# A change to a kernel

A Trainium2 kernel in Tile. Each change is traced through the code before it is run; then its result is given, and at the end why.

## The inputs

From the reference program:

~~~python
kernel_name = 'mk_cond_seq_d2_seqx_r4_11c476'
~~~

The reference program's inputs, by name, type and shape:

~~~text
x: float32 [64, 64, 256]
cond_1024: float32 [64, 256]
mask_BxSxSx11_ik0: int32 [64, 64, 64, 11]
L0_cond_W_self: float32 [256, 512]
L0_cond_b_self: float32 [256]
L0_cond_w_bias: float32 [11]
L0_cond_b_bias: float32 []
L0_cond_Wq: float32 [2, 256, 256]
L0_cond_bq: float32 [2, 256]
L0_cond_Wk: float32 [2, 256, 256]
L0_cond_bk: float32 [2, 256]
L0_cond_Wout: float32 [2, 16, 16, 256]
L0_cond_bout: float32 [2, 256]
L1_cond_Wqkv: float32 [256, 768]
L1_cond_bqkv: float32 [768]
L1_cond_Wproj: float32 [256, 256]
L1_cond_bproj: float32 [256]
L1_cond_W1: float32 [256, 1024]
L1_cond_b1: float32 [1024]
L1_cond_W2: float32 [1024, 256]
L1_cond_b2: float32 [256]
L1_cond_Wt: float32 [256, 1536]
L1_cond_bt: float32 [1536]
L1_cond_g1: float32 [256]
L1_cond_be1: float32 [256]
L1_cond_g2: float32 [256]
L1_cond_be2: float32 [256]
~~~

## The kernel

This version passes the check below.

~~~python
from contextlib import ExitStack
import concourse.bass as bass
import concourse.tile as tile
from concourse import mybir
from concourse.bass import ds, ts
from concourse.masks import make_identity
from concourse._compat import with_exitstack
F32 = mybir.dt.float32
I32 = mybir.dt.int32
AF = mybir.ActivationFunctionType
ALU = mybir.AluOpType
AX = mybir.AxisListType
PSUM = bass.MemoryType.PSUM
DRAM = bass.MemoryType.DRAM
P = 128
B, N, D = 64, 64, 256
H, HD = 16, 16
M = 20
L = 11
MLP = 1024
GB = 8
GT = GB * N
NG = B // GB
NT = GT // P
NEG = -9000000000000000.0
EPS = 1e-5
SCALE = 0.25
_COLS = [
    ("b_self", 2), ("bq0", 2), ("bq1", 2), ("bk0", 2), ("bk1", 2),
    ("bq", 2), ("bk", 2), ("bv", 2), ("bproj", 2), ("b1", 8), ("b2", 2), ("bt", 12),
    ("g1", 2), ("be1", 2), ("g2", 2), ("be2", 2),
]
COL = {}
NCOL = 0
for _n, _c in _COLS:
    COL[_n] = NCOL
    NCOL += _c
@with_exitstack
def graph_attention_then_dit_block(
    ctx: ExitStack,
    tc: tile.TileContext,
    x: bass.AP,
    x_t: bass.AP,
    cond: bass.AP,
    adj: bass.AP,
    adj_t: bass.AP,
    vecs: bass.AP,
    w_self: bass.AP,
    w_bias: bass.AP,
    b_bias: bass.AP,
    wq: bass.AP,
    wk: bass.AP,
    wout: bass.AP,
    bout: bass.AP,
    wqkv: bass.AP,
    wproj: bass.AP,
    w1: bass.AP,
    w2: bass.AP,
    wt: bass.AP,
    out: bass.AP,
):
    nc = tc.nc
    ctx.enter_context(tc.manual_schedule())
    const = ctx.enter_context(tc.tile_pool(name="const", bufs=1))
    wpool = ctx.enter_context(tc.tile_pool(name="weights", bufs=1))
    gp = ctx.enter_context(tc.tile_pool(name="group", bufs=1))
    two = ctx.enter_context(tc.tile_pool(name="two", bufs=2))
    small = ctx.enter_context(tc.tile_pool(name="small", bufs=2))
    dram = ctx.enter_context(tc.tile_pool(name="scratch", bufs=2, space=DRAM))
    ps = ctx.enter_context(tc.tile_pool(name="ps", bufs=1, space=PSUM))
    def unit(name):
        return gp.tile([P, 512], F32, tag="u", name=name, bufs=8)
    turn = [0]
    ring = [4]
    def bank(name):
        turn[0] = (turn[0] + 1) % ring[0]
        return ps.tile([P, 512], F32, tag=f"s{turn[0]}", name=name)
    def pair(which, name):
        return ps.tile([P, 2, 512], F32, tag=which, name=name)
    class Group:
        pass
    groups = [Group() for _ in range(NG)]
    def load_x(g):
        G = groups[g]
        G.x = two.tile([P, NT, D], F32, tag="x_g", name="x_g")
        nc.sync.dma_start(G.x, x[ts(g, GT), :].rearrange("(j p) f -> p j f", p=P))
    def load_xT(g):
        G = groups[g]
        G.xT = gp.tile([P, 2, GT], F32, tag="xT", name="xT")
        nc.sync.dma_start(G.xT, x_t[:, ts(g, GT)].rearrange("(c p) t -> p c t", p=P))
    def load_adj(g):
        G = groups[g]
        G.adj = []
        for src in (adj[ts(g, GT), 0 : M * L], adj_t[ts(g, GT), :]):
            a_d = two.tile([P, NT, M * L], I32, tag="a_d", name="a_d")
            nc.sync.dma_start(a_d, src.rearrange("(j p) c -> p j c", p=P))
            G.adj.append(a_d)
    def load_w(name, src, k, n, eng):
        t = wpool.tile([P, k, n], F32, tag=name, name=name)
        eng.dma_start(t, src.rearrange("(k p) n -> p k n", p=P))
        return t
    load_x(0)
    w_self_sb = load_w("w_self", w_self[0:D], 2, D, nc.scalar)
    vec = const.tile([P, NCOL], F32, name="vec")
    nc.scalar.dma_start(vec, vecs)
    cond_sb = unit("cond_sb")
    nc.sync.dma_start(cond_sb[0:B, 0:D], cond)
    w_self_q = unit("w_self_q").rearrange("p (k n) -> p k n", k=2)
    nc.sync.dma_start(w_self_q, w_self[D : 2 * D].rearrange("(k p) n -> p k n", p=P))
    load_xT(0)
    load_adj(0)
    wb = const.tile([P, L], F32, name="wb")
    nc.gpsimd.dma_start(wb, w_bias.partition_broadcast(P))
    bb = const.tile([P, 1], F32, name="bb")
    nc.gpsimd.dma_start(bb, b_bias.partition_broadcast(P))
    bout_sb = const.tile([4 * M, 2 * D], F32, name="bout_sb")
    nc.gpsimd.dma_start(bout_sb, bout.partition_broadcast(4 * M))
    wk_sb = [load_w(f"wk{d}", wk[d], 2, D, nc.scalar) for d in range(2)]
    wq_sb = [load_w(f"wq{d}", wq[d], 2, D, nc.scalar) for d in range(2)]
    wout_sb = load_w("wout", wout, 2, 2 * D, nc.scalar)
    def col(name, c):
        return vec[:, COL[name] + c : COL[name] + c + 1]
    ident = const.tile([P, P], F32, name="ident")
    make_identity(nc, ident)
    hmask = const.tile([P, 8], F32, name="hmask")
    nc.gpsimd.memset(hmask, SCALE)
    nc.gpsimd.affine_select(
        out=hmask, in_=hmask, pattern=[[-HD, 8]], compare_op=ALU.is_ge, fill=0.0, base=0, channel_multiplier=1
    )
    nc.gpsimd.affine_select(
        out=hmask, in_=hmask, pattern=[[HD, 8]], compare_op=ALU.is_ge, fill=0.0, base=HD - 1, channel_multiplier=-1
    )
    hmask4 = const.tile([P, 4], F32, name="hmask4")
    nc.gpsimd.tensor_tensor(hmask4, hmask[:, 0:4], hmask[:, 4:8], ALU.add)
    mhalf = const.tile([P, 2], F32, name="mhalf")
    nc.gpsimd.memset(mhalf, -0.5)
    vblk = const.tile([6 * M, GB, 3, 6 * HD], F32, name="vblk")
    nc.gpsimd.memset(vblk, 0.0)
    v1 = [const.tile([P, 2, 2, 8, 2, HD], F32, name=f"v1_{i}") for i in range(2)]
    for t in v1:
        nc.gpsimd.memset(t, 0.0)
    siluT = const.tile([P, 2, B], F32, name="siluT")
    qwT = const.tile([P, 2, B], F32, name="qwT")
    gate = const.tile([P, 4, B], F32, name="gate")
    amp1 = const.tile([P, 2, B], F32, name="amp1")
    off1 = const.tile([P, 2, B], F32, name="off1")
    amp2 = const.tile([P, 2, B], F32, name="amp2")
    off2 = const.tile([P, 2, B], F32, name="off2")
    def conditioning_of_self():
        pc = bank("pc")
        for c in range(2):
            nc.tensor.transpose(pc[:, ts(c, B)], cond_sb[0:B, ts(c, P)], ident[0:B, 0:B])
        condT = unit("condT")[:, 0 : 2 * B].rearrange("p (c b) -> p c b", c=2)
        nc.vector.tensor_copy(condT, pc[:, 0 : 2 * B].rearrange("p (c b) -> p c b", c=2))
        nc.scalar.activation(siluT, condT, AF.Silu)
        pq = bank("pqw")
        for c in range(2):
            for k in range(2):
                nc.tensor.matmul(
                    pq[:, ts(c, B)], w_self_q[:, k, ts(c, P)], condT[:, k, :], start=(k == 0), stop=(k == 1)
                )
        nc.vector.tensor_copy(qwT, pq[:, 0 : 2 * B].rearrange("p (c b) -> p c b", c=2))
    tp_of = {}
    def time_projection(t):
        wt_sb = unit("wt_sb").rearrange("p (k n) -> p k n", k=2)
        nc.sync.dma_start(wt_sb, wt[:, ts(t, 2 * P)].rearrange("(k p) n -> p k n", p=P))
        pt = bank("pt")
        for c in range(2):
            for k in range(2):
                nc.tensor.matmul(pt[:, ts(c, B)], wt_sb[:, k, ts(c, P)], siluT[:, k, :], start=(k == 0), stop=(k == 1))
        if t % 3 == 2:
            dst = gate[:, ts(t // 3, 2), :]
        else:
            dst = unit("tp")[:, 0 : 2 * B].rearrange("p (c b) -> p c b", c=2)
        c0 = COL["bt"] + 2 * t
        nc.vector.tensor_tensor(
            dst, pt[:, 0 : 2 * B].rearrange("p (c b) -> p c b", c=2),
            vec[:, c0 : c0 + 2].unsqueeze(2).to_broadcast([P, 2, B]), ALU.add,
        )
        tp_of[t] = dst
        if t % 3 == 1:
            amp, off, g_, be_ = ((amp1, off1, "g1", "be1"), (amp2, off2, "g2", "be2"))[t // 3]
            shift, scale = tp_of[t - 1], tp_of[t]
            for c in range(2):
                nc.vector.tensor_scalar(amp[:, c, :], scale[:, c, :], 1.0, col(g_, c), ALU.add, ALU.mult)
                nc.vector.tensor_scalar(off[:, c, :], scale[:, c, :], 1.0, col(be_, c), ALU.add, ALU.mult)
                nc.vector.tensor_tensor(off[:, c, :], off[:, c, :], shift[:, c, :], ALU.add)
    def nonzero_rows(g):
        G = groups[g]
        rs = small.tile([P, NT], F32, tag="rs", name="rs", bufs=1)
        nc.vector.tensor_reduce(rs, G.x, AX.X, ALU.add)
        nz = small.tile([P, NT], F32, tag="nz", name="nz", bufs=1)
        nc.vector.tensor_scalar(nz, rs, 0.0, None, ALU.not_equal)
        nzd = dram.tile([GT], F32, tag="nzd", name="nzd")
        nc.sync.dma_start(nzd.rearrange("(j p) -> p j", p=P), nz)
        G.nzb = gp.tile([P, GT], F32, tag="nzb", name="nzb")
        nc.sync.dma_start(G.nzb, nzd.partition_broadcast(P))
    def self_features(g, c):
        G = groups[g]
        if c == 0:
            G.sfT = two.tile([P, 2, GT], F32, tag="sfT", name="sfT")
            G.kv = gp.tile([P, 2, GB * M], F32, tag="kv", name="kv")
        tq = gp.tile([P, GT], F32, tag="tq", name="tq")
        nc.gpsimd.tensor_tensor(
            tq.rearrange("p (b n) -> p b n", n=N), G.nzb.rearrange("p (b n) -> p b n", n=N),
            qwT[:, c, ts(g, GB)].unsqueeze(2).to_broadcast([P, GB, N]), ALU.mult,
        )
        pf = bank("pf")
        for k in range(2):
            nc.tensor.matmul(pf, w_self_sb[:, k, ts(c, P)], G.xT[:, k, :], start=(k == 0), stop=(k == 1))
        nc.vector.scalar_tensor_tensor(G.sfT[:, c, :], pf, col("b_self", c), tq, ALU.add, ALU.add)
        nc.gpsimd.tensor_copy(
            G.kv[:, c, :].rearrange("p (b m) -> p b m", m=M),
            G.sfT[:, c, :].rearrange("p (b n) -> p b n", n=N)[:, :, 0:M],
        )
    def mask_step(g, i):
        G = groups[g]
        rows = NT * M
        d, what = divmod(i, 3)
        if i == 0:
            G.cnt = small.tile([P, 2 * rows], F32, tag="cnt", name="cnt", bufs=1)
            G.vb = small.tile([P, 2 * rows], F32, tag="vb", name="vb", bufs=1)
        a3 = G.adj[d].rearrange("p j (m l) -> p (j m) l", l=L) if d < 2 else None
        if d < 2 and what == 0:
            nc.vector.tensor_reduce(G.cnt[:, ts(d, rows)], a3, AX.X, ALU.add)
        elif d < 2 and what == 1:
            nc.vector.tensor_tensor(a3.bitcast(F32), a3, wb.unsqueeze(1).to_broadcast([P, rows, L]), ALU.mult)
        elif d < 2:
            nc.vector.tensor_reduce(G.vb[:, ts(d, rows)], a3.bitcast(F32), AX.X, ALU.add)
        else:
            G.keep = small.tile([P, 2, NT, M], F32, tag="keep", name="keep")
            keep_f = G.keep.rearrange("p d j m -> p (d j m)")
            nc.vector.tensor_scalar(keep_f, G.cnt, 0.0, None, ALU.is_gt)
            G.term = small.tile([P, 2, NT, M], F32, tag="term", name="term")
            term_f = G.term.rearrange("p d j m -> p (d j m)")
            nc.vector.tensor_scalar(term_f, keep_f, -1.0, -NEG, ALU.add, ALU.mult)
            nc.vector.scalar_tensor_tensor(term_f, G.vb, bb, term_f, ALU.add, ALU.add)
    def graph_v(g, h2):
        G = groups[g]
        if h2 == 0:
            G.vd = dram.tile([GB * M, 2 * D], F32, tag="vd", name="vd")
        pv = bank("pv")
        for k in range(2):
            nc.tensor.matmul(
                pv[0 : 4 * M, :], G.kv[:, k, ts(h2, 4 * M)], wout_sb[:, k, :], start=(k == 0), stop=(k == 1)
            )
        v_sb = small.tile([4 * M, 2 * D], F32, tag="v_sb", name="v_sb", bufs=1)
        nc.vector.tensor_tensor(v_sb, pv[0 : 4 * M, :], bout_sb, ALU.add)
        nc.sync.dma_start(G.vd[ts(h2, 4 * M), :], v_sb)
    def graph_v_spread(g):
        src = groups[g].vd.rearrange("(b m) (d f) -> d m b f", m=M, d=2)
        for r in range(3):
            n = (6 if r == 0 else 5) * HD
            first = 0 if r == 0 else (6 + 5 * (r - 1)) * HD
            for d in range(2):
                nc.sync.dma_start(vblk[ds((2 * r + d) * M, M), :, r, 0:n], src[d][:, :, ds(first, n)])
    def graph_k(g, d):
        G = groups[g]
        if d == 0:
            G.kT = gp.tile([P, NT, 2, 2, 2 * M], F32, tag="kT", name="kT")
        pk = bank("pk")
        for c in range(2):
            for k in range(2):
                nc.tensor.matmul(
                    pk[:, ts(c, GB * M)], wk_sb[d][:, k, ts(c, P)], G.kv[:, k, :], start=(k == 0), stop=(k == 1)
                )
        for c in range(2):
            nc.scalar.activation(
                G.kT[:, :, d, c, :], pk[:, ts(c, GB * M)].rearrange("p (j r) -> p j r", j=NT), AF.Identity,
                bias=col(f"bk{d}", c),
            )
    def graph_q(g, d, c):
        G = groups[g]
        if d == 0 and c == 0:
            G.qT = gp.tile([P, 2, 2, GT], F32, tag="qT", name="qT")
        pq = bank("pqT")
        for k in range(2):
            nc.tensor.matmul(pq, wq_sb[d][:, k, ts(c, P)], G.sfT[:, k, :], start=(k == 0), stop=(k == 1))
        nc.scalar.activation(G.qT[:, d, c, :], pq, AF.Identity, bias=col(f"bq{d}", c))
    class Tile:
        pass
    def graph_keys(g, j):
        G = groups[g]
        G.kblk = getattr(G, "kblk", {})
        kblk = G.kblk[j] = two.tile([P, 2, 2, 2, 4 * M], F32, tag="kblk", name="kblk")
        nc.gpsimd.tensor_tensor(
            kblk.rearrange("p d c s (h m) -> p (d c s) h m", h=4),
            G.kT[:, j].rearrange("p d c (s m) -> p (d c s) m", s=2).unsqueeze(2).to_broadcast([P, 8, 4, M]),
            hmask4.unsqueeze(1).unsqueeze(3).to_broadcast([P, 8, 4, M]), ALU.mult,
        )
    def graph_scores(g, j, which):
        G = groups[g]
        t = Tile()
        t.g, t.j = g, j
        t.pa = pair(which, "pa")
        kblk = G.kblk[j]
        for d in range(2):
            for c in range(2):
                for r in range(2):
                    for s in range(2):
                        nc.tensor.matmul(
                            t.pa[ts(s, N), r, ds((2 * d + c) * 4 * M, 4 * M)],
                            G.qT[ts(r, 64), d, c, ds(j * P + s * N, N)],
                            kblk[ts(r, 64), d, c, s, :], start=True, stop=True,
                        )
        return t
    def graph_masked(t):
        G, j = groups[t.g], t.j
        t.w = two.tile([P, H, 2, M], F32, tag="w", name="w")
        for d in range(2):
            nc.vector.tensor_tensor(
                t.w[:, :, d, :].rearrange("p (r h) m -> p r h m", r=2),
                t.pa[:, :, ts(d, 8 * M)].rearrange("p r (h m) -> p r h m", h=8),
                G.keep[:, d, j, :].unsqueeze(1).unsqueeze(1).to_broadcast([P, 2, 8, M]), ALU.mult,
            )
        nc.gpsimd.tensor_tensor(t.w, t.w, G.term[:, :, j, :].unsqueeze(1).to_broadcast([P, H, 2, M]), ALU.add)
    def graph_exp(t):
        wf = t.w.rearrange("p h d m -> p (h d) m")
        mx = small.tile([P, 2 * H], F32, tag="mx", name="mx")
        nc.vector.tensor_reduce(mx, wf, AX.X, ALU.max)
        nc.vector.tensor_tensor(wf, wf, mx.unsqueeze(2).to_broadcast([P, 2 * H, M]), ALU.subtract)
        nc.scalar.activation(wf, wf, AF.Exp)
    def graph_normal(t):
        wf = t.w.rearrange("p h d m -> p (h d) m")
        sm = small.tile([P, 2 * H], F32, tag="sm", name="sm")
        nc.vector.tensor_reduce(sm, wf, AX.X, ALU.add)
        nc.vector.reciprocal(sm, sm)
        nc.gpsimd.tensor_tensor(wf, wf, sm.unsqueeze(2).to_broadcast([P, 2 * H, M]), ALU.mult)
    def graph_turned(t):
        wT = t.wT = gp.tile([6 * M, 6, P], F32, tag="wT", name="wT")
        pa, pb = bank("pwa"), bank("pwb")
        for i in range(6):
            nh = 3 if i < 5 else 1
            nc.tensor.transpose(
                (pa if i < 4 else pb)[0 : 2 * nh * M, ts(i % 4, P)],
                t.w[:, ds(3 * i, nh)].rearrange("p h d m -> p (h d m)"), ident,
            )
        nc.scalar.copy(wT[:, 0:4, :], pa[0 : 6 * M, :].rearrange("p (i t) -> p i t", i=4))
        nc.scalar.copy(wT[:, 4, :], pb[0 : 6 * M, 0:P])
        nc.scalar.copy(wT[0 : 2 * M, 5, :], pb[0 : 2 * M, ts(1, P)])
    def graph_output(t, po):
        G, j, wT = groups[t.g], t.j, t.wT
        for c in range(2):
            nc.tensor.matmul(
                po[:, ts(c, P)], G.sfT[:, c, ts(j, P)], ident, start=(c == 0), stop=False, skip_group_check=True
            )
        for i in range(6):
            nh = 3 if i < 5 else 1
            for s in range(2):
                nc.tensor.matmul(
                    po[ts(s, N), ds(i * 3 * HD, nh * HD)], wT[0 : 2 * nh * M, i, ts(s, N)],
                    vblk[0 : 2 * nh * M, 2 * j + s, 0:nh, ts(i, HD)],
                    start=False, stop=(i == 5), skip_group_check=True,
                )
        if j == 0:
            G.x1 = two.tile([P, NT, D], F32, tag="x1", name="x1")
        nc.vector.scalar_tensor_tensor(G.x1[:, j, :], po[:, 0:D], 0.0, G.x[:, j, :], ALU.max, ALU.add)
    def norm_stats(key, xs, j):
        if j % 2 == 0:
            key.mv = getattr(key, "mv", {})
            key.mv[j // 2] = small.tile([P, 2, 2], F32, tag="mv", name="mv", bufs=3)
        st = small.tile([P, 6], F32, tag="st", name="st")
        nc.vector.bn_stats(st, xs[:, j, :])
        nc.vector.bn_aggr(key.mv[j // 2][:, j % 2, :], st)
    def norm_rstd(key, j2):
        key.rstd = small.tile([P, 2], F32, tag="rstd", name="rstd")
        nc.vector.tensor_scalar(key.rstd, key.mv[j2][:, :, 1], EPS, None, ALU.add)
        nc.gpsimd.tensor_tensor(key.rstd, key.rstd, mhalf, ALU.pow)
    def normed(key, xs, j2):
        key.xn = two.tile([P, 2, D], F32, tag="xn", name="xn")
        for i in range(2):
            nc.vector.tensor_scalar(
                key.xn[:, i, :], xs[:, 2 * j2 + i, :], key.mv[j2][:, i, 0:1], key.rstd[:, i : i + 1],
                ALU.subtract, ALU.mult,
            )
    def modulated(key, hT, j2, amp, off, g):
        pt = bank("phT")
        for c in range(2):
            for i in range(2):
                nc.tensor.transpose(pt[:, ds((2 * c + i) * P, P)], key.xn[:, i, ts(c, P)], ident)
        h4 = hT[:, :, ts(j2, 2 * P)].rearrange("p c (b n) -> p c b n", n=N)
        b4 = ds(g * GB + 4 * j2, 4)
        nc.vector.tensor_tensor(
            h4, pt.rearrange("p (c b n) -> p c b n", c=2, n=N),
            amp[:, :, b4].unsqueeze(3).to_broadcast([P, 2, 4, N]), ALU.mult,
        )
        nc.gpsimd.tensor_tensor(h4, h4, off[:, :, b4].unsqueeze(3).to_broadcast([P, 2, 4, N]), ALU.add)
    def new_hT(name):
        return gp.tile([P, 2, GT], F32, tag=name, name=name)
    def block_qk(g, i, c):
        G = groups[g]
        if i == 1 and c == 0:
            G.qk = gp.tile([P, 2, 2, GT], F32, tag="qk", name="qk")
        pp = bank("pqk")
        for k in range(2):
            nc.tensor.matmul(pp, wqkv_sb[:, k, ds(i * D + c * P, P)], G.hT[:, k, :], start=(k == 0), stop=(k == 1))
        nc.scalar.activation(G.qk[:, i, c, :], pp, AF.Identity, bias=col("bk" if i else "bq", c))
    def block_v(g, j2):
        pv = bank("pv1")
        for t in range(2):
            for k in range(2):
                nc.tensor.matmul(
                    pv[:, ts(t, D)], groups[g].hT[:, k, ts(2 * j2 + t, P)], wqkv_sb[:, k, 2 * D : 3 * D],
                    start=(k == 0), stop=(k == 1),
                )
        pv5 = pv.rearrange("p (t i r e) -> p t i r e", t=2, i=8, r=2)
        for r in range(2):
            nc.scalar.copy(v1[j2][ts(r, N), :, 0, :, r, :], pv5[0:N, :, :, r, :])
            nc.vector.tensor_copy(v1[j2][ts(r, N), :, 1, :, r, :], pv5[N:P, :, :, r, :])
    def block_keys(g, j):
        G = groups[g]
        G.kb = getattr(G, "kb", {})
        kb = G.kb[j] = two.tile([P, 2, 2, 4 * N], F32, tag="kb", name="kb")
        for c in range(2):
            nc.gpsimd.tensor_tensor(
                kb[:, c].rearrange("p s (h m) -> p s h m", h=4),
                G.qk[:, 1, c, ts(j, P)].rearrange("p (s m) -> p s m", s=2).unsqueeze(2).to_broadcast([P, 2, 4, N]),
                hmask4.unsqueeze(1).unsqueeze(3).to_broadcast([P, 2, 4, N]), ALU.mult,
            )
    def block_scores(g, j):
        G = groups[g]
        t = Tile()
        t.g, t.j = g, j
        t.pa = pair("pe", "psc")
        for c in range(2):
            for r in range(2):
                for s in range(2):
                    nc.tensor.matmul(
                        t.pa[ts(s, N), r, ts(c, 4 * N)], G.qk[ts(r, 64), 0, c, ds(j * P + s * N, N)],
                        G.kb[j][ts(r, 64), c, s, :], start=True, stop=True,
                    )
        return t
    def block_exp(t):
        pa3 = t.pa.rearrange("p r (h m) -> p (r h) m", m=N)
        mx = small.tile([P, H], F32, tag="mx1", name="mx1")
        nc.vector.tensor_reduce(mx, pa3, AX.X, ALU.max)
        t.pr = two.tile([P, H, N], F32, tag="pr", name="pr")
        nc.vector.tensor_tensor(t.pr, pa3, mx.unsqueeze(2).to_broadcast([P, H, N]), ALU.subtract)
        nc.scalar.activation(t.pr, t.pr, AF.Exp)
    def block_normal(t):
        sm = small.tile([P, H], F32, tag="sm1", name="sm1")
        nc.vector.tensor_reduce(sm, t.pr, AX.X, ALU.add)
        nc.vector.reciprocal(sm, sm)
        nc.gpsimd.tensor_tensor(t.pr, t.pr, sm.unsqueeze(2).to_broadcast([P, H, N]), ALU.mult)
    def block_turned(t):
        t.pT = gp.tile([P, 8, P], F32, tag="pT", name="pT")
        for q4 in range(2):
            pt = bank("ppT")
            for i in range(4):
                nc.tensor.transpose(
                    pt[:, ts(i, P)], t.pr[:, ts(q4 * 4 + i, 2), :].rearrange("p h m -> p (h m)"), ident
                )
            nc.scalar.copy(t.pT[:, ts(q4, 4), :], pt.rearrange("p (i t) -> p i t", i=4))
    def block_attended(t, pa):
        G, j = groups[t.g], t.j
        for c in range(2):
            for s in range(2):
                for i in range(4):
                    nc.tensor.matmul(
                        pa[ts(i, 32), ds(c * P + s * N, N)],
                        v1[j // 2][:, j % 2, s, 4 * c + i].rearrange("p r e -> p (r e)"),
                        t.pT[:, 4 * c + i, ts(s, N)], start=True, stop=True,
                        tile_position=(0, 32 * i),
                    )
        if j == 0:
            G.aoT = gp.tile([P, 2, GT], F32, tag="aoT", name="aoT")
        nc.vector.tensor_tensor(
            G.aoT[:, :, ts(j, P)], pa[:, 0 : 2 * P].rearrange("p (c t) -> p c t", c=2),
            vec[:, COL["bv"] : COL["bv"] + 2].unsqueeze(2).to_broadcast([P, 2, P]), ALU.add,
        )
    def gated(dst, py, bname, which, g, c):
        nc.vector.scalar_tensor_tensor(
            dst.rearrange("p (b n) -> p b n", n=N), py.rearrange("p (b n) -> p b n", n=N),
            col(bname, c), gate[:, 2 * which + c, ts(g, GB)].unsqueeze(2).to_broadcast([P, GB, N]),
            ALU.add, ALU.mult,
        )
    def block_proj(g, c):
        G = groups[g]
        py = bank("pproj")
        for k in range(2):
            nc.tensor.matmul(py, wproj_sb[:, k, ts(c, P)], G.aoT[:, k, :], start=(k == 0), stop=(k == 1))
        if c == 0:
            G.yT = []
        G.yT.append(unit("yT"))
        gated(G.yT[c], py, "bproj", 0, g, c)
    def residual(yT, dst, res, j2):
        pt = bank("pyT")
        for jj in range(2):
            for c in range(2):
                nc.tensor.transpose(pt[:, ds(jj * D + c * P, P)], yT[c][:, ts(2 * j2 + jj, P)], ident)
        nc.vector.tensor_tensor(
            dst[:, ts(j2, 2), :], pt.rearrange("p (j f) -> p j f", j=2), res[:, ts(j2, 2), :], ALU.add
        )
    def mlp_up(g, m, ps_of):
        G = groups[g]
        if m == 0:
            G.u = []
        pu = ps_of()
        for k in range(2):
            nc.tensor.matmul(pu, w1_sb[:, k, ts(m, P)], G.h2T[:, k, :], start=(k == 0), stop=(k == 1))
        G.u.append(unit("u"))
        nc.scalar.activation(G.u[m], pu, AF.Gelu, bias=col("b1", m))
    def mlp_down(g, c, ms):
        G = groups[g]
        for m in ms:
            if m == 0:
                G.py = ps.tile([P, 512], F32, tag="s3", name="py")
            nc.tensor.matmul(G.py, w2_sb[:, m, ts(c, P)], G.u[m], start=(m == 0), stop=(m == 7))
        if ms[-1] == 7:
            if c == 0:
                y = gp.tile([P, 2, GT], F32, tag="h2T", name="y2T")
                G.y2T = [y[:, i, :] for i in range(2)]
            gated(G.y2T[c], G.py, "b2", 1, g, c)
    def mlp_out(g, j2):
        G = groups[g]
        residual(G.y2T, G.x2, G.x2, j2)
        if j2 == 1:
            nc.sync.dma_start(out[ts(g, GT), :].rearrange("(j p) f -> p j f", p=P), G.x2)
    def none():
        pass
    def slot(g, j, before, fill, beside):
        ring[0] = 3
        turn[0] %= 3
        e_on, c_on = 0 <= g < NG, g + 1 < NG
        E = block_scores(g, j) if e_on else None
        C = graph_scores(g + 1, j, "pc") if c_on else None
        Eb, Cb = before
        fill(0)
        if j + 1 < NT:
            if e_on:
                block_keys(g, j + 1)
            if c_on:
                graph_keys(g + 1, j + 1)
        if E:
            block_exp(E)
        if C:
            graph_masked(C)
        if Eb:
            block_turned(Eb)
        fill(1)
        if Cb:
            graph_turned(Cb)
        if E:
            block_normal(E)
        beside(0)
        fill(2)
        if C:
            graph_exp(C)
        if Eb or Cb:
            pp = pair("pe", "pao")
        if Eb:
            block_attended(Eb, pp[:, 0])
        fill(3)
        if Cb:
            graph_output(Cb, pp[:, 1])
            norm_stats(groups[g + 1], groups[g + 1].x1, j - 1)
        if C:
            graph_normal(C)
        beside(1)
        fill(4)
        return E, C
    def boundary(g, before, first=False):
        Eb, Cb = before
        ring[0] = 4
        e_on, c_on, a_on, m_on = 0 <= g < NG, g + 1 < NG, g + 2 < NG, g - 2 >= 0
        G = groups[g] if e_on else None
        if c_on:
            graph_v(g + 1, 0)
            graph_v(g + 1, 1)
        if m_on:
            mlp_out(g - 2, 0)
            mlp_out(g - 2, 1)
        if c_on:
            graph_k(g + 1, 0)
            graph_k(g + 1, 1)
            graph_keys(g + 1, 0)
        if Eb:
            block_turned(Eb)
        if Cb:
            graph_turned(Cb)
        if c_on:
            graph_q(g + 1, 0, 0)
        if Eb or Cb:
            pp = pair("pe", "pao")
        if Eb:
            block_attended(Eb, pp[:, 0])
        if Cb:
            graph_output(Cb, pp[:, 1])
            norm_stats(G, G.x1, 3)
            norm_rstd(G, 1)
        if c_on:
            graph_v_spread(g + 1)
            graph_q(g + 1, 0, 1)
        if a_on:
            load_x(g + 2)
            load_adj(g + 2)
            load_xT(g + 2)
        if Eb:
            block_proj(g - 1, 0)
        if Cb:
            normed(G, G.x1, 1)
        if Eb:
            block_proj(g - 1, 1)
        if Cb:
            modulated(G, G.hT, 1, amp1, off1, g)
        if c_on:
            graph_q(g + 1, 1, 0)
        K = [Tile(), Tile()]
        if Eb:
            A = groups[g - 1]
            A.x2 = two.tile([P, NT, D], F32, tag="x2", name="x2")
            for j2 in range(2):
                residual(A.yT, A.x2, A.x1, j2)
                for i in range(2):
                    norm_stats(K[j2], A.x2, 2 * j2 + i)
                norm_rstd(K[j2], j2)
        if e_on:
            block_qk(g, 1, 0)
            block_qk(g, 1, 1)
            block_keys(g, 0)
        if Eb:
            for j2 in range(2):
                normed(K[j2], A.x2, j2)
        if e_on:
            block_qk(g, 0, 0)
        if Eb:
            A.h2T = new_hT("h2T")
            modulated(K[0], A.h2T, 0, amp2, off2, g - 1)
        if e_on:
            block_qk(g, 0, 1)
        if Eb:
            modulated(K[1], A.h2T, 1, amp2, off2, g - 1)
        if c_on:
            graph_q(g + 1, 1, 1)
    def period(g):
        m_on, a_on, e_on = g - 1 >= 0, g + 2 < NG, 0 <= g < NG
        banks = {}
        def up(m):
            if m_on:
                mlp_up(g - 1, m, lambda: bank("pu"))
        def up_pair(m, r):
            if m_on:
                if r == 0:
                    banks["p"] = pair("pc", "pu2")
                mlp_up(g - 1, m, lambda: banks["p"][:, r])
        def down(c, *ms):
            if m_on:
                mlp_down(g - 1, c, ms)
        def a_self(c):
            if a_on:
                self_features(g + 2, c)
        def vals(j2):
            if e_on:
                block_v(g, j2)
        def masks(*steps):
            if a_on:
                for i in steps:
                    mask_step(g + 2, i)
        def ln1_half():
            if g + 1 < NG:
                K = groups[g + 1]
                norm_rstd(K, 0)
                normed(K, K.x1, 0)
                K.hT = new_hT("hT")
                modulated(K, K.hT, 0, amp1, off1, g + 1)
        fills = [
            [lambda: up(0), lambda: vals(0), lambda: vals(1), lambda: up_pair(1, 0), lambda: up_pair(2, 1)],
            [lambda: up(3), lambda: down(0, 0, 1), lambda: down(0, 2), lambda: up_pair(4, 0), lambda: up_pair(5, 1)],
            [lambda: up(6), lambda: down(0, 3, 4), lambda: a_self(0), lambda: up_pair(7, 0), lambda: down(0, 5, 6, 7)],
            [lambda: down(1, 0, 1), lambda: down(1, 2, 3), lambda: a_self(1), lambda: down(1, 4, 5), lambda: (ln1_half(), down(1, 6, 7))],
        ]
        besides = [
            [lambda: nonzero_rows(g + 2) if a_on else None, lambda: masks(0)],
            [lambda: masks(1), lambda: masks(2)],
            [lambda: masks(3), lambda: masks(4)],
            [lambda: masks(5, 6), none],
        ]
        before = None, None
        for j in range(NT):
            before = slot(g, j, before, lambda i: fills[j][i](), lambda i: besides[j][i]())
        return before
    conditioning_of_self()
    nonzero_rows(0)
    self_features(0, 0)
    self_features(0, 1)
    wqkv_sb = load_w("wqkv", wqkv, 2, 3 * D, nc.scalar)
    wproj_sb = load_w("wproj", wproj, 2, D, nc.scalar)
    w1_sb = load_w("w1", w1, 2, MLP, nc.scalar)
    w2_sb = load_w("w2", w2, 8, D, nc.scalar)
    for i in range(7):
        mask_step(0, i)
    load_x(1)
    load_adj(1)
    before = None, None
    boundary(-1, before)
    load_xT(1)
    for t in range(6):
        time_projection(t)
    before = period(-1)
    for g in range(NG):
        boundary(g, before)
        before = period(g)
    boundary(NG, before)
    last = NG - 1
    ring[0] = 3
    for m in range(9):
        if m < 8:
            mlp_up(last, m, lambda: bank("pu"))
        if m > 0:
            mlp_down(last, 0, (m - 1,))
    mlp_down(last, 1, tuple(range(8)))
    ring[0] = 4
    mlp_out(last, 0)
    mlp_out(last, 1)
def kernel(**inputs):
    import numpy as np
    import concourse.bacc as bacc
    from concourse.bass_utils import run_bass_kernel_spmd
    a = {k: np.asarray(v) for k, v in inputs.items()}
    l0 = {k[len("L0_cond_"):]: v for k, v in a.items() if k.startswith("L0_cond_")}
    l1 = {k[len("L1_cond_"):]: v for k, v in a.items() if k.startswith("L1_cond_")}
    adj = a["mask_BxSxSx11_ik0"]
    order = np.arange(D).reshape(2, 2, 4, HD).transpose(1, 0, 2, 3).reshape(-1)
    in_order = np.concatenate([order, D + order, 2 * D + np.arange(D)])
    l1["bqkv"], l1["Wqkv"] = l1["bqkv"][in_order], l1["Wqkv"][:, in_order]
    for name in ("Wq", "bq", "Wk", "bk"):
        l0[name] = l0[name][:, order]
    v_order = np.concatenate([np.arange(r, H, 3) for r in range(3)])
    for name in ("Wout", "bout"):
        v = l0[name]
        l0[name] = v.reshape((2, H, HD) + v.shape[3 if name == "Wout" else 2 :])[:, v_order]
    vectors = [
        l0["b_self"], l0["bq"][0], l0["bq"][1], l0["bk"][0], l0["bk"][1],
        l1["bqkv"], l1["bproj"], l1["b1"], l1["b2"], l1["bt"],
        l1["g1"], l1["be1"], l1["g2"], l1["be2"],
    ]
    arrays = {
        "x": a["x"].reshape(B * N, D),
        "x_t": a["x"].reshape(B * N, D).T,
        "cond": a["cond_1024"],
        "adj": adj.reshape(B * N, N * L),
        "adj_t": adj[:, :M].transpose(0, 2, 1, 3).reshape(B * N, M * L),
        "vecs": np.concatenate([v.reshape(-1, P) for v in vectors]).T,
        "w_self": l0["W_self"].T,
        "w_bias": l0["w_bias"],
        "b_bias": l0["b_bias"].reshape(1),
        "wq": l0["Wq"].transpose(0, 2, 1),
        "wk": l0["Wk"].transpose(0, 2, 1),
        "wout": l0["Wout"].transpose(3, 0, 1, 2).reshape(D, 2 * D),
        "bout": l0["bout"].reshape(2 * D),
        "wqkv": l1["Wqkv"],
        "wproj": l1["Wproj"],
        "w1": l1["W1"],
        "w2": l1["W2"],
        "wt": l1["Wt"],
    }
    nc = bacc.Bacc("TRN2", target_bir_lowering=False, num_devices=1)
    sent, args = {}, []
    for name, v in arrays.items():
        v = np.ascontiguousarray(v)
        sent[f"in_{name}"] = v
        args.append(nc.dram_tensor(f"in_{name}", v.shape, mybir.dt.from_np(v.dtype), kind="ExternalInput").ap())
    args.append(nc.dram_tensor("out_0", (B * N, D), F32, kind="ExternalOutput").ap())
    with tile.TileContext(nc) as tc:
        graph_attention_then_dit_block(tc, *args)
    r = run_bass_kernel_spmd(nc, [sent], core_ids=[0])
    return r.results[0]["out_0"].reshape(B, N, D)
~~~

## The check

Each version is built for the chip and then run in the instruction-level simulator with its race detector on. The run must end, and the outputs must be finite and agree with the reference within bounds. A version can fail by a data race, a semaphore race, a deadlock, NaN or inf, wrong values, a read of memory that it has not written, or a refusal by the build. The simulator fills memory that was never written with NaN and refuses most reads of bytes that still belong to an earlier tile. Tile gives a tile its slot at its first write; tiles of one tag take their slots in the order in which the code first writes them, while other ready work may be reordered; a deadlock over slots is found when the kernel is built.

## Change 1, to the kernel above

~~~diff
--- before.py
+++ after.py
@@ -99,15 +99,15 @@
         t = wpool.tile([P, k, n], F32, tag=name, name=name)
         eng.dma_start(t, src.rearrange("(k p) n -> p k n", p=P))
         return t
-    load_x(0)
     w_self_sb = load_w("w_self", w_self[0:D], 2, D, nc.scalar)
+    load_xT(0)
     vec = const.tile([P, NCOL], F32, name="vec")
     nc.scalar.dma_start(vec, vecs)
     cond_sb = unit("cond_sb")
     nc.sync.dma_start(cond_sb[0:B, 0:D], cond)
+    load_x(0)
     w_self_q = unit("w_self_q").rearrange("p (k n) -> p k n", k=2)
-    nc.sync.dma_start(w_self_q, w_self[D : 2 * D].rearrange("(k p) n -> p k n", p=P))
-    load_xT(0)
+    nc.scalar.dma_start(w_self_q, w_self[D : 2 * D].rearrange("(k p) n -> p k n", p=P))
     load_adj(0)
     wb = const.tile([P, L], F32, name="wb")
     nc.gpsimd.dma_start(wb, w_bias.partition_broadcast(P))
@@ -116,8 +116,8 @@
     bout_sb = const.tile([4 * M, 2 * D], F32, name="bout_sb")
     nc.gpsimd.dma_start(bout_sb, bout.partition_broadcast(4 * M))
     wk_sb = [load_w(f"wk{d}", wk[d], 2, D, nc.scalar) for d in range(2)]
+    wout_sb = load_w("wout", wout, 2, 2 * D, nc.scalar)
     wq_sb = [load_w(f"wq{d}", wq[d], 2, D, nc.scalar) for d in range(2)]
-    wout_sb = load_w("wout", wout, 2, 2 * D, nc.scalar)
     def col(name, c):
         return vec[:, COL[name] + c : COL[name] + c + 1]
     ident = const.tile([P, P], F32, name="ident")
@@ -189,11 +189,19 @@
         G = groups[g]
         rs = small.tile([P, NT], F32, tag="rs", name="rs", bufs=1)
         nc.vector.tensor_reduce(rs, G.x, AX.X, ALU.add)
+        G.nzb = gp.tile([P, GT], F32, tag="nzb", name="nzb")
+        if g == 0:
+            nzw = unit("nzw").rearrange("p (j n) -> p j n", j=NT)
+            nc.vector.tensor_scalar(nzw, rs.unsqueeze(2).to_broadcast([P, NT, P]), 0.0, None, ALU.not_equal)
+            pz = bank("pz")
+            for j in range(NT):
+                nc.tensor.matmul(pz[:, ts(j, P)], nzw[:, j, :], ident, start=True, stop=True)
+            nc.scalar.copy(G.nzb, pz)
+            return
         nz = small.tile([P, NT], F32, tag="nz", name="nz", bufs=1)
         nc.vector.tensor_scalar(nz, rs, 0.0, None, ALU.not_equal)
         nzd = dram.tile([GT], F32, tag="nzd", name="nzd")
         nc.sync.dma_start(nzd.rearrange("(j p) -> p j", p=P), nz)
-        G.nzb = gp.tile([P, GT], F32, tag="nzb", name="nzb")
         nc.sync.dma_start(G.nzb, nzd.partition_broadcast(P))
     def self_features(g, c):
         G = groups[g]
@@ -244,7 +252,7 @@
             nc.tensor.matmul(
                 pv[0 : 4 * M, :], G.kv[:, k, ts(h2, 4 * M)], wout_sb[:, k, :], start=(k == 0), stop=(k == 1)
             )
-        v_sb = small.tile([4 * M, 2 * D], F32, tag="v_sb", name="v_sb", bufs=1)
+        v_sb = small.tile([4 * M, 2 * D], F32, tag="v_sb", name="v_sb")
         nc.vector.tensor_tensor(v_sb, pv[0 : 4 * M, :], bout_sb, ALU.add)
         nc.sync.dma_start(G.vd[ts(h2, 4 * M), :], v_sb)
     def graph_v_spread(g):
@@ -405,8 +413,8 @@
                 )
         pv5 = pv.rearrange("p (t i r e) -> p t i r e", t=2, i=8, r=2)
         for r in range(2):
-            nc.scalar.copy(v1[j2][ts(r, N), :, 0, :, r, :], pv5[0:N, :, :, r, :])
-            nc.vector.tensor_copy(v1[j2][ts(r, N), :, 1, :, r, :], pv5[N:P, :, :, r, :])
+            for s in range(2):
+                nc.scalar.copy(v1[j2][ts(r, N), s, :, :, r, :], pv5[ts(s, N), :, :, r, :])
     def block_keys(g, j):
         G = groups[g]
         G.kb = getattr(G, "kb", {})
@@ -458,7 +466,7 @@
                 for i in range(4):
                     nc.tensor.matmul(
                         pa[ts(i, 32), ds(c * P + s * N, N)],
-                        v1[j // 2][:, j % 2, s, 4 * c + i].rearrange("p r e -> p (r e)"),
+                        v1[j // 2][:, s, j % 2, 4 * c + i].rearrange("p r e -> p (r e)"),
                         t.pT[:, 4 * c + i, ts(s, N)], start=True, stop=True,
                         tile_position=(0, 32 * i),
                     )
@@ -491,41 +499,40 @@
         nc.vector.tensor_tensor(
             dst[:, ts(j2, 2), :], pt.rearrange("p (j f) -> p j f", j=2), res[:, ts(j2, 2), :], ALU.add
         )
-    def mlp_up(g, m, ps_of):
+    def mlp_up(g, m):
         G = groups[g]
         if m == 0:
             G.u = []
-        pu = ps_of()
+        pu = bank("pu")
         for k in range(2):
             nc.tensor.matmul(pu, w1_sb[:, k, ts(m, P)], G.h2T[:, k, :], start=(k == 0), stop=(k == 1))
         G.u.append(unit("u"))
         nc.scalar.activation(G.u[m], pu, AF.Gelu, bias=col("b1", m))
-    def mlp_down(g, c, ms):
+    def mlp_down(g, c, *ms):
         G = groups[g]
         for m in ms:
             if m == 0:
                 G.py = ps.tile([P, 512], F32, tag="s3", name="py")
             nc.tensor.matmul(G.py, w2_sb[:, m, ts(c, P)], G.u[m], start=(m == 0), stop=(m == 7))
-        if ms[-1] == 7:
-            if c == 0:
-                y = gp.tile([P, 2, GT], F32, tag="h2T", name="y2T")
-                G.y2T = [y[:, i, :] for i in range(2)]
-            gated(G.y2T[c], G.py, "b2", 1, g, c)
+    def mlp_gated(g, c):
+        G = groups[g]
+        if c == 0:
+            y = gp.tile([P, 2, GT], F32, tag="h2T", name="y2T")
+            G.y2T = [y[:, i, :] for i in range(2)]
+        gated(G.y2T[c], G.py, "b2", 1, g, c)
     def mlp_out(g, j2):
         G = groups[g]
         residual(G.y2T, G.x2, G.x2, j2)
         if j2 == 1:
             nc.sync.dma_start(out[ts(g, GT), :].rearrange("(j p) f -> p j f", p=P), G.x2)
-    def none():
-        pass
-    def slot(g, j, before, fill, beside):
+    def slot(g, j, before, fill):
         ring[0] = 3
         turn[0] %= 3
         e_on, c_on = 0 <= g < NG, g + 1 < NG
+        Eb, Cb = before
         E = block_scores(g, j) if e_on else None
         C = graph_scores(g + 1, j, "pc") if c_on else None
-        Eb, Cb = before
-        fill(0)
+        fill("f0")
         if j + 1 < NT:
             if e_on:
                 block_keys(g, j + 1)
@@ -537,55 +544,51 @@
             graph_masked(C)
         if Eb:
             block_turned(Eb)
-        fill(1)
         if Cb:
             graph_turned(Cb)
+        fill("d0")
         if E:
             block_normal(E)
-        beside(0)
-        fill(2)
+        fill("f1")
         if C:
             graph_exp(C)
-        if Eb or Cb:
-            pp = pair("pe", "pao")
-        if Eb:
-            block_attended(Eb, pp[:, 0])
-        fill(3)
+        if Eb:
+            block_attended(Eb, pair("pe", "pao")[:, 0])
         if Cb:
-            graph_output(Cb, pp[:, 1])
+            graph_output(Cb, pair("pc", "po")[:, 0])
             norm_stats(groups[g + 1], groups[g + 1].x1, j - 1)
+        fill("f2")
         if C:
             graph_normal(C)
-        beside(1)
-        fill(4)
+        fill("d1")
+        fill("f3")
         return E, C
-    def boundary(g, before, first=False):
+    def boundary(g, before):
         Eb, Cb = before
         ring[0] = 4
         e_on, c_on, a_on, m_on = 0 <= g < NG, g + 1 < NG, g + 2 < NG, g - 2 >= 0
         G = groups[g] if e_on else None
         if c_on:
-            graph_v(g + 1, 0)
+            graph_k(g + 1, 0)
+            graph_k(g + 1, 1)
+        if m_on and g < NG:
+            mlp_gated(g - 2, 1)
+        if c_on:
             graph_v(g + 1, 1)
-        if m_on:
+            graph_keys(g + 1, 0)
+        if m_on and g < NG:
             mlp_out(g - 2, 0)
             mlp_out(g - 2, 1)
-        if c_on:
-            graph_k(g + 1, 0)
-            graph_k(g + 1, 1)
-            graph_keys(g + 1, 0)
         if Eb:
             block_turned(Eb)
         if Cb:
             graph_turned(Cb)
         if c_on:
             graph_q(g + 1, 0, 0)
-        if Eb or Cb:
-            pp = pair("pe", "pao")
-        if Eb:
-            block_attended(Eb, pp[:, 0])
+        if Eb:
+            block_attended(Eb, pair("pe", "pao")[:, 0])
         if Cb:
-            graph_output(Cb, pp[:, 1])
+            graph_output(Cb, pair("pc", "po")[:, 0])
             norm_stats(G, G.x1, 3)
             norm_rstd(G, 1)
         if c_on:
@@ -593,8 +596,8 @@
             graph_q(g + 1, 0, 1)
         if a_on:
             load_x(g + 2)
+            load_xT(g + 2)
             load_adj(g + 2)
-            load_xT(g + 2)
         if Eb:
             block_proj(g - 1, 0)
         if Cb:
@@ -614,6 +617,8 @@
                 for i in range(2):
                     norm_stats(K[j2], A.x2, 2 * j2 + i)
                 norm_rstd(K[j2], j2)
+        if g == NG:
+            mlp_down(g - 2, 1, *range(4))
         if e_on:
             block_qk(g, 1, 0)
             block_qk(g, 1, 1)
@@ -624,91 +629,152 @@
         if e_on:
             block_qk(g, 0, 0)
         if Eb:
-            A.h2T = new_hT("h2T")
+            A.h2T = new_hT("h2T") if g < NG else gp.tile([P, 2, GT], F32, tag="hT", name="h2T")
             modulated(K[0], A.h2T, 0, amp2, off2, g - 1)
+        if g == NG:
+            mlp_down(g - 2, 1, *range(4, 8))
         if e_on:
             block_qk(g, 0, 1)
         if Eb:
             modulated(K[1], A.h2T, 1, amp2, off2, g - 1)
         if c_on:
             graph_q(g + 1, 1, 1)
+        if a_on:
+            nonzero_rows(g + 2)
+    def half_normed(g, step):
+        G = groups[g]
+        if step == 0:
+            norm_rstd(G, 0)
+        elif step == 1:
+            normed(G, G.x1, 0)
+        else:
+            G.hT = new_hT("hT")
+            modulated(G, G.hT, 0, amp1, off1, g)
     def period(g):
-        m_on, a_on, e_on = g - 1 >= 0, g + 2 < NG, 0 <= g < NG
-        banks = {}
-        def up(m):
-            if m_on:
-                mlp_up(g - 1, m, lambda: bank("pu"))
-        def up_pair(m, r):
-            if m_on:
-                if r == 0:
-                    banks["p"] = pair("pc", "pu2")
-                mlp_up(g - 1, m, lambda: banks["p"][:, r])
+        m, n, a = g - 1, g + 1, g + 2
+        def up(*ms):
+            return [(mlp_up, m, i) for i in ms] if m >= 0 else []
         def down(c, *ms):
-            if m_on:
-                mlp_down(g - 1, c, ms)
-        def a_self(c):
-            if a_on:
-                self_features(g + 2, c)
-        def vals(j2):
-            if e_on:
-                block_v(g, j2)
+            return [(mlp_down, m, c) + ms] if m >= 0 and (g < NG - 1 or c == 0) else []
         def masks(*steps):
-            if a_on:
-                for i in steps:
-                    mask_step(g + 2, i)
-        def ln1_half():
-            if g + 1 < NG:
-                K = groups[g + 1]
-                norm_rstd(K, 0)
-                normed(K, K.x1, 0)
-                K.hT = new_hT("hT")
-                modulated(K, K.hT, 0, amp1, off1, g + 1)
+            return [(mask_step, a, i) for i in steps] if a < NG else []
+        def ahead(f, *args):
+            return [(f, a) + args] if a < NG else []
+        def next_(f, *args):
+            return [(f, n) + args] if n < NG else []
         fills = [
-            [lambda: up(0), lambda: vals(0), lambda: vals(1), lambda: up_pair(1, 0), lambda: up_pair(2, 1)],
-            [lambda: up(3), lambda: down(0, 0, 1), lambda: down(0, 2), lambda: up_pair(4, 0), lambda: up_pair(5, 1)],
-            [lambda: up(6), lambda: down(0, 3, 4), lambda: a_self(0), lambda: up_pair(7, 0), lambda: down(0, 5, 6, 7)],
-            [lambda: down(1, 0, 1), lambda: down(1, 2, 3), lambda: a_self(1), lambda: down(1, 4, 5), lambda: (ln1_half(), down(1, 6, 7))],
-        ]
-        besides = [
-            [lambda: nonzero_rows(g + 2) if a_on else None, lambda: masks(0)],
-            [lambda: masks(1), lambda: masks(2)],
-            [lambda: masks(3), lambda: masks(4)],
-            [lambda: masks(5, 6), none],
+            {
+                "d0": masks(0),
+                "f1": [(block_v, g, 0)],
+                "f2": [(block_v, g, 1)],
+                "d1": masks(1),
+                "f3": up(0, 1, 2, 3),
+            },
+            {
+                "f0": down(0, 0, 1),
+                "d0": masks(2),
+                "f1": ahead(self_features, 0),
+                "f2": ahead(self_features, 1),
+                "d1": masks(3),
+                "f3": up(4, 5),
+            },
+            {
+                "f0": down(0, 2, 3),
+                "d0": masks(4),
+                "f1": down(0, 4, 5),
+                "f2": ahead(graph_v, 0),
+                "d1": masks(5) + next_(half_normed, 0),
+                "f3": up(6, 7),
+            },
+            {
+                "f0": down(0, 6, 7),
+                "d0": masks(6) + next_(half_normed, 1) + ([(mlp_gated, m, 0)] if m >= 0 else []),
+                "f1": down(1, 0, 1, 2),
+                "f2": next_(half_normed, 2),
+                "f3": down(1, 3, 4, 5, 6, 7),
+            },
         ]
         before = None, None
         for j in range(NT):
-            before = slot(g, j, before, lambda i: fills[j][i](), lambda i: besides[j][i]())
+            def fill(where):
+                for f, *args in fills[j].get(where, []):
+                    f(*args)
+            before = slot(g, j, before, fill)
         return before
+    def first_period():
+        graph_keys(0, 1)
+        c = [graph_scores(0, 0, "pc"), graph_scores(0, 1, "pe")]
+        for i in range(2):
+            graph_masked(c[i])
+        time_projection(0)
+        time_projection(1)
+        graph_keys(0, 2)
+        for i in range(2):
+            graph_exp(c[i])
+        nonzero_rows(1)
+        for i in range(2):
+            graph_normal(c[i])
+        graph_keys(0, 3)
+        time_projection(2)
+        c += [graph_scores(0, 2, "pc"), graph_scores(0, 3, "pe")]
+        for i in range(2):
+            graph_turned(c[i])
+            graph_masked(c[2 + i])
+            if i == 0:
+                self_features(1, 0)
+            graph_output(c[i], bank("po"))
+            norm_stats(groups[0], groups[0].x1, i)
+            graph_exp(c[2 + i])
+            mask_step(1, i)
+        half_normed(0, 0)
+        self_features(1, 1)
+        for i in range(2):
+            graph_normal(c[2 + i])
+            mask_step(1, 2 + i)
+        half_normed(0, 1)
+        graph_v(1, 0)
+        half_normed(0, 2)
+        graph_turned(c[2])
+        time_projection(3)
+        graph_output(c[2], bank("po"))
+        norm_stats(groups[0], groups[0].x1, 2)
+        time_projection(4)
+        time_projection(5)
+        for i in range(4, 7):
+            mask_step(1, i)
+        return None, c[3]
     conditioning_of_self()
     nonzero_rows(0)
     self_features(0, 0)
     self_features(0, 1)
+    for i in range(7):
+        mask_step(0, i)
+    graph_v(0, 0)
+    boundary(-1, (None, None))
     wqkv_sb = load_w("wqkv", wqkv, 2, 3 * D, nc.scalar)
     wproj_sb = load_w("wproj", wproj, 2, D, nc.scalar)
     w1_sb = load_w("w1", w1, 2, MLP, nc.scalar)
     w2_sb = load_w("w2", w2, 8, D, nc.scalar)
-    for i in range(7):
-        mask_step(0, i)
-    load_x(1)
-    load_adj(1)
-    before = None, None
-    boundary(-1, before)
-    load_xT(1)
-    for t in range(6):
-        time_projection(t)
-    before = period(-1)
+    before = first_period()
     for g in range(NG):
         boundary(g, before)
         before = period(g)
     boundary(NG, before)
     last = NG - 1
+    mlp_gated(last - 1, 1)
     ring[0] = 3
-    for m in range(9):
-        if m < 8:
-            mlp_up(last, m, lambda: bank("pu"))
-        if m > 0:
-            mlp_down(last, 0, (m - 1,))
-    mlp_down(last, 1, tuple(range(8)))
+    turn[0] = 0
+    for i in range(9):
+        if i < 8:
+            mlp_up(last, i)
+        if i == 1:
+            mlp_out(last - 1, 0)
+            mlp_out(last - 1, 1)
+        if i > 0:
+            mlp_down(last, 0, i - 1)
+    mlp_gated(last, 0)
+    mlp_down(last, 1, *range(8))
+    mlp_gated(last, 1)
     ring[0] = 4
     mlp_out(last, 0)
     mlp_out(last, 1)
~~~

### Trace

1. Hunks in order.
   - Loads: `load_x(0)` and `load_xT(0)` are reordered, `w_self_q` moves to the scalar queue, and `wout` loads before `wq`.
   - `nonzero_rows`: group 0 uses `nzw` (tag `u`), a bank and `nzb`.
   - `graph_v`: `v_sb` goes from 1 to 2 bufs.
   - `block_v` / `block_attended`: dims 1 and 2 of `v1` are swapped, and all copies run on ScalarE.
   - `mlp_up` / `mlp_down` / `mlp_gated`: the gate is split from the last matmul.
   - `slot`: fills are named; `graph_output` uses a `pc` pair instead of half of `pe`.
   - `boundary`: order changes; for `g == NG` the second `mlp_down` moves here and `h2T` borrows tag `hT`.
   - `period`, `first_period` and the tail are new lists and order. Tags touched include `u`, `s0`..`s3`, `pc`, `pe`, `h2T`, `hT`.

2. Is the group 0 path right? `nzw[k, j, m]` holds the flag of row k for every m, and `matmul(pz[:, ts(j, P)], nzw[:, j, :], ident)` gives `out[m, n] = flag[n]`. That is the broadcast `nzb` wants. Four outputs of 512 B fill one 2 KiB bank, each with `start=True` on its own columns and no later accumulation, so clearing the bits harms nothing. `rs` is written by the reduce before it is read. Closed.

3. Does `v_sb` fit? Per partition: const about 24360 B, weights 38912, `group` 64256, `two` 70528, `small` about 8900 with the second 2048. The sum is about 206950 B. The Trainium skill's SBUF page gives about 208 KiB usable, 212992 B, so about 6000 B remain. Closed.

4. Is `v1` consistent? The write is `v1[j2][ts(r, N), s, :, :, r, :]`, with free shape (t, i, e) = (2, 8, 16), from `pv5[ts(s, N), :, :, r, :]`, which has the same shape. The read is `v1[j // 2][:, s, j % 2, 4 * c + i]`. Partitions start at 0 or 64, ScalarE may read PSUM, and cells off the diagonal keep the memset zero. Closed.

5. Does `G.py` on `s3` collide with the boundary banks in mid-run? `boundary(g)` calls `graph_k` (two banks, ring 4) before `mlp_gated(g - 2, 1)`. A `pk` on `s3` must wait for that gate. The gate runs on VectorE and needs only matmuls already issued in slot 3; `graph_k` is evacuated by ScalarE. The wait therefore goes one way. Closed.

6. `first_period`: `w` has two slots, and `graph_masked(c[2 + i])` follows `graph_turned(c[i])`. `wT` has one slot, and `graph_output(c[0])` precedes the next `graph_turned`. `kblk` slots are freed by the scores issued before `graph_keys(0, 2)` and `graph_keys(0, 3)`. `time_projection` units are few and consumed in order. Closed.

7. Tag `u` at the end. `unit` has `bufs=8`. In `period(NG-1)`, g = 7 and m = 6, and `up` runs 0..7, so `G.u` of group 6 takes all eight slots. The `down` helper returns a list only when `m >= 0 and (g < NG - 1 or c == 0)`. For g = 7 and c = 1 it returns `[]`. So `u[0]`..`u[7]` of group 6 have one reader still to come: `mlp_down(6, 1, ...)` in `boundary(NG)`.

8. What allocates tag `u` before that reader? In `boundary(8)`, `Eb` is set (group 7, tile 3). `block_proj(7, 0)` and `block_proj(7, 1)` do `G.yT.append(unit("yT"))`, and `gated` writes each on VectorE. These are the ninth and tenth tiles of the tag. Each needs a `u` slot of group 6 freed, the first freed being after `mlp_down(6, 1, 0..)`.

9. Order on TensorE in `boundary(8)`: `block_turned`, `block_attended`, `block_proj` twice, `residual(A.yT, ...)` twice, and only then `if g == NG: mlp_down(g - 2, 1, *range(4))`. The transposes in `residual` read `yT[c]`. Chain: transpose waits for `yT`; `yT` waits for a slot; the slot waits for `mlp_down(6, 1, 0)`, which stands behind the transpose. In code order this is a cycle.

10. Could the build lift `mlp_down` ahead of the residual as ready work? `tc.manual_schedule()` already keeps TensorE in the written order; besides, it writes `py` with tag `s3`, one slot, so tag order can be checked too by counting `turn`.
    - Start 0, ring 4. Setup takes 2 + 1 + 2 + 1 = 6 banks, `boundary(-1)` 7, `first_period` 6 + 6 + 2 + 3 + 1 + 1 = 19. Total 32, so turn 0.
    - `boundary(0)` takes 2 + 1 + 2 + 4 + 1 + 4 = 14: turn 2. `period(0)` takes 18 under ring 3: turn 2.
    - `boundary(1)` takes 22: turn 0. `period(1)` takes 26: turn 2.
    - For g = 2..5 each boundary takes 24 (no change) and each period 26 (+2 mod 3): turn 1, 0, 2, 1.
    - `boundary(6)` 24: turn 1. `period(6)` 23: turn 0.
    - `boundary(7)` takes 17: turn 1. `period(7)` takes 6 + 4 + 4 + 2 = 16: turn 2.

11. `boundary(8)` from turn 2, ring 4: `block_turned` gets s3, s0; `block_proj` s1, s2; `residual` s3, s0; then `py` on s3; `modulated` s1, s2. The first `residual` bank `pt` is on `s3`, and it is first written before `py` in the code. Tiles of one tag are first written in code order, so `py` cannot pass `pt`. `pt` needs `yT[0]`, `yT[0]` needs a `u` slot, and that slot needs the matmul into `py`. The cycle holds even with reordering.

12. Can anything free a `u` slot otherwise? Every one of the eight has a `c == 1` read (`G.u[m]`, m in 0..7), the first four in the first call and the rest after `modulated(K[0], ...)`. Older users (`condT`, `wt_sb`, `tp`, earlier `yT`) are released long before and hold no slot. The author moved `h2T` to tag `hT` for `g == NG`, which frees the `h2T` tag held by `y2T`, but `yT` stays in tag `u`.

13. Remaining: `mlp_gated(last - 1, 1)` after `boundary(NG)` reads `py`, and neither later `modulated` bank is s3, so that part adds no second cycle. The tail sets `turn[0] = 0` with ring 3, which keeps the `bank()` tiles of its loop away from s3.

14. The forecast: arithmetic, shapes and space hold. The delayed second `mlp_down` of group 6 keeps all eight `u` slots occupied while `yT` of group 7 needs two, and TensorE reaches the readers of `yT` first. The cycle does not depend on timing and should show as a slot deadlock at build.

Verdict before the run: it deadlocks (chance of passing: 5 in 100).

### Result

The version deadlocked.

~~~text
DeadlockException: Deadlock detected!
Tile yT_6112 (needed by I-6113, InstTensorScalarPtr from kernel.py::480) is waiting for a slot of tag 'u' of pool 'group' (bufs=8); all of that tag's slots are held by u_5876, u_5881, u_5886, u_5891, u_5952, u_5957, u_6018, u_6023.
If the tiles on a line above must be live at the same time, raise bufs= for their tag or give some of them another tag.
  line 830, in kernel: with tile.TileContext(nc) as tc:
~~~

## Trying a fix

Steps 7 to 11 found it: `yT_6112` is group 7's first `yT`, and the eight holders `u_5876` to `u_6023` are group 6's `G.u`. The repair must give that `yT` pair room outside `u`; tag `xT`, idle since `self_features(7, 1)`, has exactly the size.

~~~diff
--- before.py
+++ after.py
@@ -490,5 +490,9 @@
         if c == 0:
             G.yT = []
-        G.yT.append(unit("yT"))
+            if g == NG - 1:
+                y = gp.tile([P, 2, GT], F32, tag="xT", name="yT")
+                G.yT = [y[:, i, :] for i in range(2)]
+        if g < NG - 1:
+            G.yT.append(unit("yT"))
         gated(G.yT[c], py, "bproj", 0, g, c)
     def residual(yT, dst, res, j2):
~~~

Group 7's `yT` no longer waits for a `u` slot, so `residual` can run and the delayed `mlp_down` calls follow. The space total is unchanged. In `boundary(NG)` both `modulated` banks are s1 and s2, clear of `py` on s3, and the tail's `u` tiles come after the last read of group 6's. `x2` and `h2T` are also free in order. What remains is a value or race fault that the build stop hid. Chance of passing: 90 in 100.

The patched version passed the check.

The run confirms that, with group 7's `yT` pair in tag `xT`, the build ends and the outputs pass; the patched version was not run on a chip. The patch cures the fault and keeps the whole change; it gives up only the one tag for all `yT` tiles. So room outside `u` is not the only repair, as the try's "must" has it. Another place is `boundary(NG)`: both `mlp_down` calls and `mlp_gated(last - 1, 1)` ahead of `block_proj`, which would give up their place between the later steps; that version was not run.

## Why change 1 failed

The rule comes from the check's text: a tile takes its slot at its first write, so the ninth tile of a tag with `bufs=8` waits until one of the eight has had its last use, here its last read. The old kernel ran the `c == 1` matmuls of group 6 inside slot 3 of `period(7)`, before any `yT` of group 7, and left only those of group 7 to the tail.

The build stops, so no program exists.

The trace in hindsight. Steps 7 to 9 decided it, and they hold. Steps 10 and 11 excluded a lift of `mlp_down`; recounting gives the same bank totals, turn 2 at `boundary(8)`, and `s3` for both `residual` and `py`. The pass of the patched version bears out step 13, that `py` on `s3` adds no second cycle, and it bears out steps 2 to 4 on `nzw`, `v_sb` and `v1`, which the patched version keeps. One clause of step 12 is wrong as worded: the move of `h2T` to tag `hT` does not free tag `h2T`, which `y2T` of group 6 holds until `mlp_out(last - 1, 1)`; it spares the new `h2T` the wait for that slot. The trace does not mention that `nonzero_rows(1)` is called twice, in `boundary(-1)` and in `first_period`; the patched version keeps both calls and passes, so the second is redundant work and no fault.

To carry over. When a change postpones the last readers of a tag that is full, list every later tile of that tag before those readers, and follow whether the readers wait for the first write of that new tile, be it through the order on an engine, through data or through the slots of another tag.
